# A change to a kernel

A Trainium2 kernel in Tile for eight cores. Each change is traced through the code before it is run; then its result is given, and at the end why.

## The inputs

From the reference program:

~~~python
kernel_name = 'mk_xattn_ffn_d1_seqx_r2_3bedf5'
~~~

The reference program's inputs, by name, type and shape, before any split over the cores:

~~~text
x: bfloat16 [4, 2048, 512]
ctx_1024: bfloat16 [4, 154, 512]
L0_xattn_Wq: bfloat16 [512, 1024]
L0_xattn_Wkv: bfloat16 [512, 2048]
L0_xattn_Wout: bfloat16 [1024, 512]
L0_xattn_bout: bfloat16 [512]
L0_ffn_w1: bfloat16 [2048, 512]
L0_ffn_b1: bfloat16 [2048]
L0_ffn_w2: bfloat16 [512, 2048]
L0_ffn_b2: bfloat16 [512]
L0_ffn_gamma: bfloat16 [512]
L0_ffn_beta: bfloat16 [512]
~~~

## The kernel

This version passes the check below.

~~~python
import contextlib
import concourse.bass as bass
from concourse import mybir
from concourse.libnrt import PhysicalAddress, get_dma_mask_from_physical, logical_to_physical_core_id
from concourse.masks import make_identity
F32 = mybir.dt.float32
BF = mybir.dt.bfloat16
FP16 = mybir.dt.float16
I16 = mybir.dt.int16
ALU = mybir.AluOpType
ACT = mybir.ActivationFunctionType
AX = mybir.AxisListType
D, HID, CTX, INNER = 512, 2048, 154, 1024
HALF = CTX // 2
EPS = 1e-5
GROUP = 256
KD = D // 128
KH = HID // 128
KI = INNER // 128
RANKS = [list(range(8))]
def phys_of(arm, logical):
    return logical_to_physical_core_id(logical, arm.node_id_4, trn_type="TRN2")
def input_shard_spec():
    b = ("core_a", "core_b")
    c = ("core_a", "core_b", "hbm")
    return {
        "x": (b, None, None),
        "ctx_1024": (b, None, None),
        "L0_ffn_w1": (c, None),
        "L0_ffn_w2": (None, c),
    }
def kernel(tc, ins, outs):
    nc = tc.nc
    x, ctx = ins["x"], ins["ctx_1024"]
    wkv, wout, bout = ins["L0_xattn_Wkv"], ins["L0_xattn_Wout"], ins["L0_xattn_bout"]
    w1, b1, w2, b2 = ins["L0_ffn_w1"], ins["L0_ffn_b1"], ins["L0_ffn_w2"], ins["L0_ffn_b2"]
    gamma, beta = ins["L0_ffn_gamma"], ins["L0_ffn_beta"]
    out = outs[0][:, :, :].rearrange("b (s h) n -> s b h n", h=2)
    with contextlib.ExitStack() as es:
        P = lambda name, bufs=1, **k: es.enter_context(tc.tile_pool(name=name, bufs=bufs, **k))
        const = P("const")
        work = P("work", 2)
        grp = P("grp", 2)
        ps = P("ps", 1, space=bass.MemoryType.PSUM)
        pro_stack = contextlib.ExitStack()
        pro = pro_stack.enter_context(tc.tile_pool(name="pro", bufs=1))
        es.enter_context(tc.manual_schedule(engines={mybir.EngineType.Pool, mybir.EngineType.DVE, mybir.EngineType.PE, mybir.EngineType.Activation}))
        odd = nc.scalar.partition_id() % 2
        mine = lambda ap: ap.rearrange("(l h) n -> l (h n)", h=2)[:, bass.ds(odd * D, D)]
        w1s = pro.tile([128, 2, D], BF, name="w1s")
        nc.sync.dma_start(out=w1s[:], in_=w1[:, :].rearrange("(s p) n -> p s n", p=128))
        w2s = pro.tile([128, KD, 256], BF, name="w2s")
        ca = pro.tile([128, 2, D], BF, name="ca")
        nc.sync.dma_start(out=ca[0:HALF, :, :], in_=ctx[0, :, :].rearrange("(p t) n -> p t n", t=2))
        cs = pro.tile([128, D], BF, name="cs")
        nc.scalar.dma_start(out=cs[0:HALF, :], in_=mine(ctx[0, :, :]))
        rows = const.tile([1, D], BF, name="rows")
        b1r = const.tile([KH, 128], BF, name="b1r")
        wv = [pro.tile([128, KD, 512], BF, name=f"wv{i}") for i in range(2)]
        wo = [pro.tile([128, 4, D], BF, name=f"wo{i}") for i in range(2)]
        load_v = lambda i, eng: eng.dma_start(out=wv[i][:], in_=wkv[:, INNER + 512 * i : INNER + 512 * (i + 1)].rearrange("(k p) n -> p k n", p=128))
        load_v(0, nc.sync)
        nc.sync.dma_start(out=b1r[:], in_=b1[:].rearrange("(t p) -> t p", p=128))
        order = (1, 2, 3, 0)
        xs = {g: const.tile([128, 2, D], BF, name=f"xs{g}") for g in order}
        def load_x(g, eng):
            return eng.dma_start(out=xs[g][:], in_=mine(x[0, g * 512 : (g + 1) * 512, :]).rearrange("(t p) n -> p t n", t=2))
        ident = const.tile([128, 128], BF, name="ident")
        make_identity(nc, ident[:])
        ones = const.tile([128, 128], F32, name="ones")
        nc.vector.memset(ones[:], 1.0)
        ones_bf = const.tile([128, 128], BF, name="ones_bf")
        nc.vector.memset(ones_bf[:], 1.0)
        fill = const.tile([128, D], BF, name="fill")
        nc.vector.memset(fill[:], 0.0)
        nhalf = const.tile([128, 2], F32, name="nhalf")
        nc.vector.memset(nhalf[:], -0.5)
        warm = const.tile([128, 2], F32, name="warm")
        nc.scalar.activation(out=warm[:], in_=nhalf[:], func=ACT.Gelu)
        stat = const.tile([128, 2, 8], F32, name="stat")
        w1q = const.tile([128, 2, 8, D], BF, name="w1q")
        w2q = const.tile([128, 2, 8, D], BF, name="w2q")
        part = const.tile([128, 2], F32, name="part")
        junk = pro.tile([128, 2, D], BF, name="junk")
        mcol = const.tile([128, 2], F32, name="mcol")
        sw = const.tile([128, 2], F32, name="sw")
        w1o = pro.tile([128, 2, KD, 128], BF, name="w1o")
        w2o = pro.tile([128, 2, KD, 128], BF, name="w2o")
        gb = const.tile([128, D], BF, name="gb")
        bb = const.tile([128, D], BF, name="bb")
        b2b = const.tile([128, D], BF, name="b2b")
        b1c = const.tile([128, KH], F32, name="b1c")
        tot = const.tile([128, 2], F32, name="tot")
        wp = [None, None]
        w2c = w2s[:].rearrange("p k (s n) -> p s k n", s=2)
        wn = (w1s[:].rearrange("p s (k n) -> p s k n", k=KD), w2c)
        wo_, wq_ = (w1o, w2o), (w1q, w2q)
        def reach(i):
            nc.scalar.activation(out=junk[:], in_=(w1s, w2s)[i][:].rearrange("p a b -> p (a b)").rearrange("p (a b) -> p a b", a=2), func=ACT.Abs, accum_out=part[:, i : i + 1])
            inc = cc.remote_dma_broadcast_einops(stat[:, i], part[:, i : i + 1], remote_sem=cc.sems[3 * i], repeat="R p f -> S p (R f)")
            cc.wait_inc(cc.sems[3 * i], inc, acquire=[stat[:, i]])
        def warm_up(n):
            for _ in range(n):
                nc.tensor.matmul(idle[:], ones_bf[:], fill[:], start=True, stop=True)
        def turn(i):
            wp[i] = ps.tile([128, 2, KD, 128], BF, name="wp", tag=("z", "o")[i], bufs=(3, 2)[i])
            for s in range(2):
                for k in range(KD):
                    nc.tensor.transpose(wp[i][:, s, k, :], wn[i][:, s, k, :], ident[:])
        def total(i):
            mp = ps.tile([128, 8], F32, name="mp", tag="mi", bufs=1)
            nc.tensor.matmul(mp[:], ones[:], stat[:, i], start=True, stop=True)
            nc.vector.tensor_reduce(out=tot[:, i : i + 1], in_=mp[:], axis=AX.X, op=ALU.add)
            nc.vector.tensor_scalar(out=mcol[:, i : i + 1], in0=tot[:, i : i + 1], scalar1=1.0 / (D * HID), scalar2=EPS, op0=ALU.mult, op1=ALU.max)
            nc.vector.reciprocal(out=sw[:, i : i + 1], in_=mcol[:, i : i + 1])
        def ternary(i, s):
            wi = work.tile([128, KD, 128], I16, name="wi")
            nc.vector.tensor_scalar(out=wi[:], in0=wp[i][:, s], scalar1=sw[:, i : i + 1], scalar2=-1.0, op0=ALU.mult, op1=ALU.max)
            nc.vector.tensor_scalar(out=wo_[i][:, s], in0=wi[:], scalar1=1.0, scalar2=None, op0=ALU.min)
            inc = cc.remote_dma_broadcast_einops(wq_[i][:, s], wo_[i][:, s].rearrange("p a b -> p (a b)"), remote_sem=cc.sems[1 + 3 * i + s], repeat="R p f -> S p R f")
            waits.append((1 + 3 * i + s, inc, wq_[i][:, s]))
        idle = ps.tile([128, D], F32, name="idle", tag="z", bufs=3)
        waits = []
        weights = contextlib.ExitStack()
        cc = weights.enter_context(tc.collective(replica_groups=RANKS, shared_outs=[stat[:], w1q[:], w2q[:]], sems=6))
        warm_up(6)
        reach(0)
        load_v(1, nc.scalar)
        nc.scalar.dma_start(out=rows[:], in_=bout[None, :])
        for i in range(2):
            nc.scalar.dma_start(out=wo[i][:], in_=wout[512 * i : 512 * (i + 1), :].rearrange("(k p) n -> p k n", p=128))
        load_x(order[0], nc.scalar)
        for v, dst in ((gamma, gb), (beta, bb)):
            nc.scalar.dma_start(out=dst[:], in_=v[None, :].to_broadcast([128, D]))
        nc.scalar.dma_start(out=w2s[:], in_=w2[:, :].rearrange("(o p) n -> p o n", p=128))
        turn(0)
        mt = ps.tile([128, KD], F32, name="mt", tag="o", bufs=2)
        for k in range(KD):
            for t in range(2):
                nc.tensor.matmul(mt[:, k : k + 1], ca[0:HALF, t, k * 128 : (k + 1) * 128], ones_bf[0:HALF, 0:1], start=t == 0, stop=t == 1)
        cm = pro.tile([128, KD], BF, name="cm")
        nc.vector.tensor_scalar(out=cm[:], in0=mt[:], scalar1=1.0 / CTX, scalar2=None, op0=ALU.mult)
        ct = pro.tile([128, KD, HALF], BF, name="ct")
        warm_up(3)
        cp = ps.tile([128, KD, 80], BF, name="cp", tag="tr", bufs=2)
        for k in range(KD):
            nc.tensor.transpose(cp[:, k, 0:HALF], cs[0:HALF, k * 128 : (k + 1) * 128], ident[:HALF, :HALF])
        nc.vector.tensor_copy(out=ct[:], in_=cp[:, :, 0:HALF])
        vt = pro.tile([128, KI, 128], BF, name="vt")
        vm = pro.tile([128, KI], BF, name="vm")
        vmp = ps.tile([128, KI], F32, name="vmp", tag="o", bufs=2)
        cols_of = lambda n, k: wv[n // 4][:, k, (n % 4) * 128 : (n % 4 + 1) * 128]
        def mean_value(i):
            for n in range(4 * i, 4 * i + 4):
                for k in range(KD):
                    nc.tensor.matmul(vmp[:, n : n + 1], cols_of(n, k), cm[:, k : k + 1], start=k == 0, stop=k == KD - 1)
        def values(i):
            vp = ps.tile([128, 4, HALF], F32, name="vp", tag="tr", bufs=2)
            for j in range(4):
                for k in range(KD):
                    nc.tensor.matmul(vp[:, j, :], cols_of(4 * i + j, k), ct[:, k, :], start=k == 0, stop=k == KD - 1)
            nc.scalar.copy(out=vt[:, 4 * i : 4 * i + 4, 0:HALF], in_=vp[:])
        mean_value(0)
        values(0)
        mean_value(1)
        nc.vector.tensor_copy(out=vm[:], in_=vmp[:])
        total(0)
        ternary(0, 0)
        ternary(0, 1)
        values(1)
        warm_up(1)
        load_x(order[1], nc.scalar)
        up = ps.tile([128, D], F32, name="up", tag="o", bufs=2)
        up1 = ps.tile([128, D], F32, name="up1", tag="z", bufs=3)
        nc.tensor.matmul(up[:], ones_bf[0:1, :], rows[:], start=True, stop=False)
        def mean_out(i, u, stop):
            for n in range(4 * i, 4 * i + 4):
                nc.tensor.matmul(u[:], vm[:, n : n + 1].to_broadcast([128, 128]), wo[i][:, n % 4, :], start=False, stop=stop and n == KI - 1)
        mean_out(0, up, False)
        mean_out(1, up, True)
        b1p = ps.tile([128, KH], BF, name="b1p", tag="mi", bufs=1)
        nc.tensor.transpose(b1p[:], b1r[:], ident[:KH, :KH])
        nc.scalar.copy(out=b1c[:], in_=b1p[:])
        nc.tensor.matmul(up1[:], ones_bf[0:1, :], rows[:], start=True, stop=False)
        mean_out(0, up1, False)
        mean_out(1, up1, False)
        nc.tensor.matmul(up1[:], ident[:], xs[order[0]][:, 1, :], start=False, stop=True)
        nc.gpsimd.tensor_copy(out=vt[:, :, HALF:128], in_=vm[:].unsqueeze(2).to_broadcast([128, KI, 128 - HALF]))
        ub = const.tile([128, D], F32, name="ub")
        ub2 = const.tile([128, D], F32, name="ub2")
        us = const.tile([128, D], F32, name="us")
        def special():
            uq = ps.tile([128, D], F32, name="uq", tag="tr", bufs=2)
            nc.tensor.matmul(uq[:], ones_bf[0:1, :], rows[:], start=True, stop=False)
            for n in range(KI):
                nc.tensor.matmul(uq[:], vt[:, n, :], wo[n // 4][:, n % 4, :], start=False, stop=n == KI - 1)
            return uq
        hq, xb = {}, {}
        def residual(g):
            if g == order[0]:
                nc.gpsimd.tensor_tensor(out=ub2[:], in0=ub[:], in1=b2b[:], op=ALU.add)
            if g == 0:
                nc.gpsimd.tensor_tensor(out=us[:], in0=us[:], in1=b2b[:], op=ALU.add)
            xb[g] = grp.tile([128, 2, D], F32, name="xb", bufs=3)
            for t in range(2):
                nc.gpsimd.tensor_tensor(out=xb[g][:, t, :], in0=xs[g][:, t, :], in1=us[:] if g + t == 0 else ub2[:], op=ALU.add)
        def norm(g, hd_act=False):
            T = range(2)
            first = g == order[0]
            x1 = work.tile([128, 2, D], F32, name="x1")
            st = work.tile([128, 2, 6], F32, name="st")
            mv = work.tile([128, 2, 2], F32, name="mv")
            vv = work.tile([128, 2], F32, name="vv")
            r = work.tile([128, 2], F32, name="r")
            nmr = work.tile([128, 2], F32, name="nmr")
            xh = work.tile([128, 2, D], FP16, name="xh")
            h = work.tile([128, 2, D], FP16, name="y")
            mx = work.tile([128, 2], F32, name="mx")
            inv = work.tile([128, 2], F32, name="inv")
            s = work.tile([128, 2], F32, name="s")
            qi = work.tile([128, 2, D], I16, name="qi")
            hd = work.tile([128, 2, D], BF, name="hd")
            cols = [slice(t, t + 1) for t in T]
            def x1_(t):
                nc.gpsimd.tensor_tensor(out=x1[:, t, :], in0=xs[g][:, t, :], in1=us[:] if g + t == 0 else ub[:], op=ALU.add)
            def bn_(*c):
                for t in c:
                    nc.vector.bn_stats(out=st[:, t, :], in_=x1[:, t, :])
                for t in c:
                    nc.vector.bn_aggr(out=mv[:, t, :], in_=st[:, t, :])
                c = slice(c[0], c[-1] + 1)
                nc.vector.tensor_scalar(out=vv[:, c], in0=mv[:, c, 1], scalar1=1.0 + EPS, scalar2=EPS * EPS, op0=ALU.mult, op1=ALU.add)
                nc.gpsimd.tensor_tensor(out=r[:, c], in0=vv[:, c], in1=nhalf[:, c], op=ALU.pow)
            def nmr_(*c):
                d = slice(c[0], c[-1] + 1)
                nc.vector.scalar_tensor_tensor(out=nmr[:, d], in0=mv[:, d, 0], scalar=-1.0, in1=r[:, d], op0=ALU.mult, op1=ALU.mult)
            def xh_(t):
                if not first:
                    return nc.gpsimd.tensor_scalar(out=xh[:, t, :], in0=x1[:, t, :], scalar1=r[:, cols[t]], scalar2=nmr[:, cols[t]], op0=ALU.mult, op1=ALU.add)
                nc.scalar.activation(out=xh[:, t, :], in_=up1[:], func=ACT.Identity, bias=nmr[:, cols[t]], scale=r[:, cols[t]])
            def y_(t):
                (nc.gpsimd if g == order[1] and t else nc.vector).tensor_tensor(out=h[:, t, :], in0=xh[:, t, :], in1=gb[:], op=ALU.mult)
            def h_(t):
                nc.vector.tensor_tensor(out=h[:, t, :], in0=h[:, t, :], in1=bb[:], op=ALU.add)
            def mx_(t):
                nc.vector.tensor_reduce(out=mx[:, cols[t]], in_=h[:, t, :], axis=AX.X, op=ALU.max, apply_absolute_value=True)
            def inv_(t):
                nc.vector.tensor_scalar(out=inv[:, cols[t]], in0=mx[:, cols[t]], scalar1=EPS, scalar2=1.0 / 127.0, op0=ALU.max, op1=ALU.mult)
            def s_(t):
                nc.vector.reciprocal(out=s[:, cols[t]], in_=inv[:, cols[t]])
            def qi_(t):
                nc.vector.tensor_scalar(out=qi[:, t, :], in0=h[:, t, :], scalar1=s[:, cols[t]], scalar2=127.0, op0=ALU.mult, op1=ALU.min)
            def hd_(t):
                if g == order[1] and t == 0:
                    nc.gpsimd.tensor_scalar(out=hd[:, t, :], in0=qi[:, t, :], scalar1=inv[:, cols[t]], scalar2=1.0, op0=ALU.mult, op1=ALU.mult)
                elif hd_act:
                    nc.scalar.activation(out=hd[:, t, :], in_=qi[:, t, :], func=ACT.Copy, scale=inv[:, cols[t]])
                else:
                    nc.vector.tensor_scalar(out=hd[:, t, :], in0=qi[:, t, :], scalar1=inv[:, cols[t]], scalar2=None, op0=ALU.mult)
            if first:
                nc.vector.tensor_tensor(out=x1[:, 0, :], in0=xs[g][:, 0, :], in1=up[:], op=ALU.add)
                nc.scalar.copy(out=ub[:], in_=up[:])
                bn_(0)
                nc.vector.scalar_tensor_tensor(out=x1[:, 0, :], in0=x1[:, 0, :], scalar=mv[:, 0, 0:1], in1=gb[:], op0=ALU.subtract, op1=ALU.mult)
                nc.vector.scalar_tensor_tensor(out=h[:, 0, :], in0=x1[:, 0, :], scalar=r[:, 0:1], in1=bb[:], op0=ALU.mult, op1=ALU.add)
                nc.vector.bn_stats(out=st[:, 1, :], in_=up1[:])
                nc.vector.bn_aggr(out=mv[:, 1, :], in_=st[:, 1, :])
                nc.vector.tensor_scalar(out=vv[:, 1:2], in0=mv[:, 1:2, 1], scalar1=1.0 + EPS, scalar2=EPS * EPS, op0=ALU.mult, op1=ALU.add)
                nc.gpsimd.tensor_tensor(out=r[:, 1:2], in0=vv[:, 1:2], in1=nhalf[:, 1:2], op=ALU.pow)
                yield
                mx_(0)
                nmr_(1)
                xh_(1)
                inv_(0)
                s_(0)
                qi_(0)
                hd_(0)
                yield hd
                for f in (y_, h_, mx_, inv_, s_, qi_, hd_):
                    f(1)
                yield hd
                return
            for t in T:
                x1_(t)
            yield
            bn_(0, 1)
            yield
            nmr_(0, 1)
            xh_(0)
            yield
            xh_(1)
            yield
            for f, t in ((y_, 0), (h_, 0), (mx_, 0), (y_, 1), (inv_, 0), (h_, 1), (s_, 0), (mx_, 1), (qi_, 0), (inv_, 1), (hd_, 0), (s_, 1), (qi_, 1), (hd_, 1)):
                f(t)
            yield hd
        def to_channels(g, hd, ts=(0, 1), copy=nc.scalar.copy):
            if 0 in ts:
                hq[g] = grp.tile([128, KD, GROUP], BF, name="hq", bufs=2)
            for t in ts:
                tp = ps.tile([128, KD, 128], BF, name="tp", tag="tr", bufs=2)
                for k in range(KD):
                    nc.tensor.transpose(tp[:, k, :], hd[:, t, k * 128 : (k + 1) * 128], ident[:])
                copy(out=hq[g][:, :, t * 128 : (t + 1) * 128], in_=tp[:])
        whole = [(i, 0, GROUP) for i in range(KH)]
        split = [(i, t * 128, t * 128 + 128) for t in range(2) for i in range(6)] + whole[6:]
        def layer1(g, hooks, chunks=whole):
            G = grp.tile([128, KH, GROUP], BF, name="G")
            for n, (i, c0, c1) in enumerate(chunks):
                z = ps.tile([128, D], F32, name="z", tag="z", bufs=3)[:, c0:c1]
                s, r = i // 8, i % 8
                j = 2 * r + s
                for k in range(KD):
                    nc.tensor.matmul(z, w1q[:, s, r, k * 128 : (k + 1) * 128], hq[g][:, k, c0:c1], start=k == 0, stop=k == KD - 1)
                nc.scalar.activation(out=G[:, i, c0:c1], in_=z, func=ACT.Gelu, bias=b1c[:, j : j + 1], scale=mcol[:, 0:1])
                hooks.get(n, lambda: None)()
            return G
        class Quant:
            def __init__(self, G):
                self.G = G
                self.acc = work.tile([128, 4, GROUP], BF, name="acc")
            def absolute(self, dst, c):
                nc.vector.tensor_scalar(out=dst[:].bitcast(I16), in0=self.G[:, c * 4 : c * 4 + 4, :].bitcast(I16), scalar1=0x7FFF, scalar2=None, op0=ALU.bitwise_and)
            def partial(self, *cs):
                for c in cs:
                    ab = self.acc if c == 0 else work.tile([128, 4, GROUP], BF, name="ab")
                    self.absolute(ab, c)
                    if c:
                        nc.vector.tensor_tensor(out=self.acc[:], in0=self.acc[:], in1=ab[:], op=ALU.max)
            def fold(self):
                acc = self.acc
                nc.vector.tensor_tensor(out=acc[:, 0:2, :], in0=acc[:, 0:2, :], in1=acc[:, 2:4, :], op=ALU.max)
                nc.vector.tensor_tensor(out=acc[:, 0, :], in0=acc[:, 0, :], in1=acc[:, 1, :], op=ALU.max)
            def rowmax(self):
                ap_ = ps.tile([128, 2, 128], BF, name="ap_", tag="mi", bufs=1)
                for i in range(2):
                    nc.tensor.transpose(ap_[:, i, :], self.acc[:, 0, i * 128 : (i + 1) * 128], ident[:])
                m2 = work.tile([128, 2], F32, name="m2")
                nc.vector.tensor_reduce(out=m2[:], in_=ap_[:], axis=AX.X, op=ALU.max)
                iv = work.tile([128, 2], F32, name="iv")
                nc.vector.tensor_scalar(out=iv[:], in0=m2[:], scalar1=EPS, scalar2=1.0 / 127.0, op0=ALU.max, op1=ALU.mult)
                self.s2 = work.tile([128, 2], BF, name="s2")
                with nc.allow_low_precision("quant scale, used consistently"):
                    nc.vector.reciprocal(out=self.s2[:], in_=iv[:])
            def scale(self, between=lambda: None):
                self.spread()
                self.multiply(0)
                between()
                for c in range(1, 4):
                    self.multiply(c)
            def spread(self):
                sp = ps.tile([128, 2, 128], F32, name="sp", tag="mi", bufs=1)
                for i in range(2):
                    nc.tensor.matmul(sp[:, i, :], self.s2[:, i : i + 1].to_broadcast([128, 128]), ident[:], start=True, stop=True)
                is2 = work.tile([128, 2], F32, name="is2")
                nc.vector.reciprocal(out=is2[:], in_=self.s2[:])
                self.c2 = work.tile([128, 2], F32, name="c2", bufs=4)
                nc.vector.tensor_scalar(out=self.c2[:], in0=is2[:], scalar1=mcol[:, 1:2], scalar2=None, op0=ALU.mult)
                self.sb = work.tile([128, GROUP], BF, name="sb")
                nc.vector.tensor_copy(out=self.sb[:], in_=sp[:].rearrange("p a b -> p (a b)"))
                self.Q = grp.tile([128, KH, GROUP], BF, name="Q")
            def multiply(self, c, pool=True):
                G4 = self.G[:, c * 4 : c * 4 + 4, :]
                nc.vector.tensor_tensor(out=G4.bitcast(I16), in0=G4, in1=self.sb[:].unsqueeze(1).to_broadcast([128, 4, GROUP]), op=ALU.mult)
                if c < 2:
                    (nc.gpsimd if c == 0 and pool else nc.vector).tensor_copy(out=self.Q[:, c * 4 : c * 4 + 4, :], in_=G4.bitcast(I16))
            def finish(self, cs=(2, 3), width=4):
                for c in cs:
                    for j in range(c * 4, c * 4 + 4, width):
                        nc.scalar.copy(out=self.Q[:, j : j + width, :], in_=self.G[:, j : j + width, :].bitcast(I16))
        w2f = w2q[:].rearrange("p s r n -> p (s r) n")
        def layer2(g, q, t, hooks={}, c0=0, c1=D):
            o = ps.tile([128, D], F32, name="o", tag="o", bufs=2)
            for j in range(KH):
                nc.tensor.matmul(o[:, c0:c1], q.Q[:, j, t * 128 : (t + 1) * 128], w2f[:, j, c0:c1], start=j == 0, stop=j == KH - 1)
                hooks.get(j, lambda: None)()
            nc.vector.scalar_tensor_tensor(out=ev[:, g, 0, t, c0:c1], in0=o[:, c0:c1], scalar=q.c2[:, t : t + 1], in1=xb[g][:, t, c0:c1], op0=ALU.mult, op1=ALU.add)
        def send(piece, g, t0, t1, c0=0, c1=D):
            flat = lambda a: a.rearrange("p t n -> p (t n)") if t1 - t0 > 1 else a[:, 0]
            recv = cc.sems[piece]
            for arm in tc.SwitchCoreId([mybir.EngineType.Pool, mybir.EngineType.SP], n=256):
                rank = arm.logical % 8
                base = arm.logical - rank
                root = phys_of(arm, base)
                if rank == 0:
                    if piece == 0:
                        cc.wait_entry_barrier(synchronizes=[])
                    total = 0
                    for r in range(1, 8):
                        total += get_dma_mask_from_physical(phys_of(arm, base + r), root).bit_count()
                    cc.wait_inc(recv, total, acquire=[ev[:, g, :, t0:t1, c0:c1]])
                    for t in range(t0, t1):
                        r0 = g * 256 + t * 128
                        for h in range(2):
                            nc.sync.dma_start(out=out[r0 : r0 + 128, :, h, c0:c1], in_=ev[:, g, h::2, t, c0:c1])
                else:
                    pa = PhysicalAddress.from_phys(root)
                    cc.remote_dma(
                        flat(ev[:, g, rank, t0:t1, c0:c1]), flat(ev[:, g, 0, t0:t1, c0:c1]),
                        remote_sem=recv, pid=pa.pnc, routing_id=pa.rid,
                        dma_engine_mask=get_dma_mask_from_physical(phys_of(arm, base + rank), root))
        g0, g1, g2, g3 = order
        n0, n1, n2, n3 = (norm(g, i > 1) for i, g in enumerate(order))
        next(n0)
        uq = special()
        reach(1)
        turn(1)
        hd0 = next(n0)
        for g in order[2:]:
            load_x(g, nc.scalar)
        nc.scalar.dma_start(out=b2b[:], in_=b2[None, :].to_broadcast([128, D]))
        to_channels(g0, hd0, [0])
        nc.scalar.copy(out=us[:], in_=uq[:])
        next(n0)
        next(n1)
        def arrive(k=None):
            for _ in range(k or len(waits)):
                k, inc, dst = waits.pop(0)
                cc.wait_inc(cc.sems[k], inc, acquire=[dst])
        def second_shard():
            arrive(1)
            next(n1)
            next(n1)
            ternary(1, 0)
            box.update(h=next(n1))
            ternary(1, 1)
            arrive()
            weights.close()
        box = {}
        def run(*fs):
            return lambda: [f() for f in fs]
        step = lambda n: lambda: next(n)
        warm_up(2)
        arrive(1)
        G = layer1(g0, {
            3: lambda: to_channels(g0, hd0, [1]), 4: step(n1), 5: lambda: total(1), 9: second_shard,
            19: lambda: to_channels(g1, box["h"])}, split)
        next(n2)
        residual(g0)
        q0 = Quant(G)
        q0.partial(0, 1, 2)
        q0.partial(3)
        q0.fold()
        pro_stack.close()
        evp = P("evp")
        ev = evp.tile([128, 4, 8, 2, D], BF, name="ev")
        G = layer1(g1, {6: run(q0.rowmax, step(n2)), 8: lambda: q0.scale(run(step(n2), step(n2)))})
        q0.finish(width=2)
        next(n3)
        residual(g1)
        hd2 = next(n2)
        q1 = Quant(G)
        q1.partial(0, 1)
        cc = es.enter_context(tc.collective(replica_groups=RANKS, shared_outs=[ev[:]], sems=9))
        layer2(g0, q0, 0)
        q1.partial(2, 3)
        q1.fold()
        next(n3)
        layer2(g0, q0, 1, {5: lambda: to_channels(g2, hd2)})
        send(0, g0, 0, 2)
        G = layer1(g2, {5: q1.rowmax, 7: lambda: q1.scale(run(step(n3), step(n3)))})
        q1.finish()
        residual(g2)
        hd3 = next(n3)
        q2 = Quant(G)
        q2.partial(0, 1)
        layer2(g1, q1, 0)
        q2.partial(2, 3)
        q2.fold()
        layer2(g1, q1, 1, {3: lambda: to_channels(g3, hd3)})
        residual(g3)
        send(1, g1, 0, 2)
        G = layer1(g3, {2: q2.rowmax, 5: q2.scale})
        q2.finish()
        q3 = Quant(G)
        q3.partial(0, 1, 2, 3)
        q3.fold()
        layer2(g2, q2, 0, {10: q3.rowmax, 15: q3.spread})
        send(2, g2, 0, 1)
        early = [{0: run(*[lambda c=c: q3.multiply(c, False) for c in range(3)])}, {0: run(lambda: q3.multiply(3), q3.finish)}]
        piece = 3
        for g, q, t, cuts in ((g2, q2, 1, (0, 256, D)), (g3, q3, 0, (0, 256, D)), (g3, q3, 1, (0, 256, D))):
            for c0, c1 in zip(cuts, cuts[1:]):
                layer2(g, q, t, early.pop(0) if early else {}, c0, c1)
                send(piece, g, t, t + 1, c0, c1)
                piece += 1
~~~

## The check

Each version is built for the chip and then run in the instruction-level simulator with its race detector on. The run must end, and the outputs must be finite and agree with the reference within bounds. A version can fail by a data race, a semaphore race, a deadlock, NaN or inf, wrong values, a read of memory that it has not written, or a refusal by the build. The simulator fills memory that was never written with NaN and refuses most reads of bytes that still belong to an earlier tile. Tile gives a tile its slot at its first write; tiles of one tag take their slots in the order in which the code first writes them, while other ready work may be reordered; a deadlock over slots is found when the kernel is built. The race detector takes semaphore waits and drains, with what follows from them, as order. Queue order serves between TensorE's matmuls and transposes, except in the row-tile case below; on another engine it does not order a compute instruction's write after an earlier compute instruction's read, whatever the distance. It also counts as data races, when nothing orders them, two engines on one PSUM bank and 32-partition quadrant, reads included; two matmuls from different row tiles of one tiling mode into one bank and quadrant; and two Pool instructions in which different Q7 cores both read or both write the same 16 partitions, the cores being counted from each operand's start partition. A wait on an engine's compute instruction covers its earlier compute instructions. Most reads of SBUF or PSUM bytes last written under another tensor's name are refused, padding included.

## Change 1, to the kernel above

~~~diff
--- before.py
+++ after.py
@@ -284,6 +284,19 @@
                 x1_(t)
             yield
             bn_(0, 1)
+            if g == order[1]:
+                nc.vector.scalar_tensor_tensor(out=x1[:, 0, :], in0=x1[:, 0, :], scalar=mv[:, 0, 0:1], in1=gb[:], op0=ALU.subtract, op1=ALU.mult)
+                nmr_(1)
+                nc.vector.scalar_tensor_tensor(out=h[:, 0, :], in0=x1[:, 0, :], scalar=r[:, 0:1], in1=bb[:], op0=ALU.mult, op1=ALU.add)
+                xh_(1)
+                y_(1)
+                for f, t in ((mx_, 0), (inv_, 0), (s_, 0), (qi_, 0), (hd_, 0)):
+                    f(t)
+                yield
+                for f in (h_, mx_, inv_, s_, qi_, hd_):
+                    f(1)
+                yield hd
+                return
             yield
             nmr_(0, 1)
             xh_(0)
@@ -301,18 +314,69 @@
                 for k in range(KD):
                     nc.tensor.transpose(tp[:, k, :], hd[:, t, k * 128 : (k + 1) * 128], ident[:])
                 copy(out=hq[g][:, :, t * 128 : (t + 1) * 128], in_=tp[:])
-        whole = [(i, 0, GROUP) for i in range(KH)]
-        split = [(i, t * 128, t * 128 + 128) for t in range(2) for i in range(6)] + whole[6:]
-        def layer1(g, hooks, chunks=whole):
+        def chunk(g, z, i, c0=0, c1=GROUP):
+            for k in range(KD):
+                nc.tensor.matmul(z, w1q[:, i // 8, i % 8, k * 128 : (k + 1) * 128], hq[g][:, k, c0:c1], start=k == 0, stop=k == KD - 1)
+        def gelu(G, z, i, c0=0, c1=GROUP):
+            j = 2 * (i % 8) + i // 8
+            nc.scalar.activation(out=G[:, i, c0:c1], in_=z, func=ACT.Gelu, bias=b1c[:, j : j + 1], scale=mcol[:, 0:1])
+        def bank():
+            return ps.tile([128, D], F32, name="z", tag="z", bufs=3)
+        def layer1(g, hooks, lag=0, pack=0):
             G = grp.tile([128, KH, GROUP], BF, name="G")
-            for n, (i, c0, c1) in enumerate(chunks):
-                z = ps.tile([128, D], F32, name="z", tag="z", bufs=3)[:, c0:c1]
-                s, r = i // 8, i % 8
-                j = 2 * r + s
-                for k in range(KD):
-                    nc.tensor.matmul(z, w1q[:, s, r, k * 128 : (k + 1) * 128], hq[g][:, k, c0:c1], start=k == 0, stop=k == KD - 1)
-                nc.scalar.activation(out=G[:, i, c0:c1], in_=z, func=ACT.Gelu, bias=b1c[:, j : j + 1], scale=mcol[:, 0:1])
-                hooks.get(n, lambda: None)()
+            acts = []
+            for i in range(KH):
+                if i % 2 or i == 0 or i >= pack:
+                    z, at = bank(), 0
+                chunk(g, z[:, at : at + GROUP], i)
+                acts.append((z[:, at : at + GROUP], i))
+                at += GROUP
+                while len(acts) > (lag if i + 1 < pack else 0):
+                    gelu(G, *acts.pop(0))
+                hooks.get(i, lambda: None)()
+            return G
+        def layer1_first(g, second, hooks):
+            G = grp.tile([128, KH, GROUP], BF, name="G")
+            lo, hi = slice(0, 128), slice(128, 256)
+            z = {}
+            for cs in ((0,), (1, 2), (3, 4), (5, 6), (7, 8)):
+                zb = bank()
+                for n, i in enumerate(cs):
+                    z[i] = zb[:, n * GROUP : (n + 1) * GROUP]
+                    chunk(g, z[i][:, lo], i, 0, 128)
+                    if i == 5:
+                        second()
+                if cs[0] < 5:
+                    for i in cs:
+                        gelu(G, z[i][:, lo], i, 0, 128)
+            hooks[0]()
+            acts = []
+            def emit(lag):
+                while len(acts) > lag:
+                    gelu(G, *acts.pop(0))
+            halves = ((0, 1), (2, 3, 4))
+            for n in range(2):
+                for i in halves[n]:
+                    if i == halves[n][0]:
+                        zb = bank()
+                    zi = zb[:, 128 * (i - halves[n][0]) :][:, lo]
+                    chunk(g, zi, i, 128, 256)
+                    acts.append((zi, i, 128, 256))
+                emit(0)
+                cs = ((5, 6), (7, 8))[n]
+                for i in cs:
+                    chunk(g, z[i][:, hi], i, 128, 256)
+                    acts.append((z[i], i))
+                emit(0)
+            hooks[1]()
+            for cs in ((9, 10), (11, 12), (13, 14), (15,)):
+                zb = bank()
+                for n, i in enumerate(cs):
+                    zi = zb[:, n * GROUP : (n + 1) * GROUP]
+                    chunk(g, zi, i)
+                    acts.append((zi, i))
+                emit(2 if i < 15 else 0)
+                hooks.get(i, lambda: None)()
             return G
         class Quant:
             def __init__(self, G):
@@ -418,8 +482,7 @@
                 cc.wait_inc(cc.sems[k], inc, acquire=[dst])
         def second_shard():
             arrive(1)
-            next(n1)
-            next(n1)
+            total(1)
             ternary(1, 0)
             box.update(h=next(n1))
             ternary(1, 1)
@@ -431,9 +494,8 @@
         step = lambda n: lambda: next(n)
         warm_up(2)
         arrive(1)
-        G = layer1(g0, {
-            3: lambda: to_channels(g0, hd0, [1]), 4: step(n1), 5: lambda: total(1), 9: second_shard,
-            19: lambda: to_channels(g1, box["h"])}, split)
+        G = layer1_first(g0, lambda: to_channels(g0, hd0, [1]), {
+            0: step(n1), 1: second_shard, 14: lambda: to_channels(g1, box["h"])})
         next(n2)
         residual(g0)
         q0 = Quant(G)
@@ -443,19 +505,22 @@
         pro_stack.close()
         evp = P("evp")
         ev = evp.tile([128, 4, 8, 2, D], BF, name="ev")
-        G = layer1(g1, {6: run(q0.rowmax, step(n2)), 8: lambda: q0.scale(run(step(n2), step(n2)))})
+        G = layer1(g1, {6: q0.rowmax, 8: run(q0.scale, step(n2))}, lag=1, pack=8)
         q0.finish(width=2)
+        q1 = Quant(G)
+        q1.partial(0)
+        next(n2)
+        next(n2)
+        q1.partial(1)
+        hd2 = next(n2)
         next(n3)
         residual(g1)
-        hd2 = next(n2)
-        q1 = Quant(G)
-        q1.partial(0, 1)
         cc = es.enter_context(tc.collective(replica_groups=RANKS, shared_outs=[ev[:]], sems=9))
         layer2(g0, q0, 0)
         q1.partial(2, 3)
         q1.fold()
         next(n3)
-        layer2(g0, q0, 1, {5: lambda: to_channels(g2, hd2)})
+        layer2(g0, q0, 1, {8: lambda: to_channels(g2, hd2)})
         send(0, g0, 0, 2)
         G = layer1(g2, {5: q1.rowmax, 7: lambda: q1.scale(run(step(n3), step(n3)))})
         q1.finish()
~~~

### Trace

1. The hunks, in order.
   - `norm`: a branch for `g == order[1]` after `bn_(0, 1)`. It touches x1, h, nmr, xh, mx, inv, s, qi, hd, and leaves one yield before the one that gives `hd`.
   - `chunk`, `gelu`, `bank`: layer 1 split into helpers, tag "z", bufs 3.
   - `layer1`: gains `lag` and `pack`, with two 256-column chunks per bank when packed.
   - `layer1_first`: new order of half and whole chunks for g0, with hooks 0, 1 and 14.
   - `second_shard`: the two `next(n1)` calls go, and `total(1)` enters after `arrive(1)`.
   - The call for g0 uses `layer1_first`. The call for g1 uses `lag=1, pack=8`.
   - After it, n2's steps and `q1.partial` are moved. The `to_channels(g2, hd2)` hook moves from 5 to 8.

2. The count of `n1` steps. The first `next(n1)` runs `x1_` for both t. Hook 0 runs `bn_(0, 1)` and the new branch as far as `hd_(0)`. `second_shard` then gets `hd` from `box.update(h=next(n1))`, after `h_`, `mx_`, `inv_`, `s_`, `qi_`, `hd_` for t=1. Three nexts meet three yields, so `box["h"]` is the tile.

3. Operands of the new branch. `x1[:, 0, :]` is rewritten in place by VectorE after `bn_stats` has read it, and Tile tracks that dependency. The second `scalar_tensor_tensor` needs `r[:, 0:1]`, written by the Pool `pow` in `bn_`. `nmr_(1)` forms slice 1:2, and `xh_(1)` runs on Pool from `x1[:, 1, :]`, which the in-place op leaves alone. `y_(1)` is on Pool and reads the xh that Pool wrote at the same partitions, so each core reads its own 16. `h[:, 0, :]` is written before `mx_(0)`. All operands are SBUF and the dtypes match those of the g0 branch, so this place holds.

4. Can the "z" slots deadlock in `layer1_first`? Call the slots A, B, C. Chunk 0 takes A, (1, 2) B, (3, 4) C, each with its gelus issued. (5, 6) takes A after gelu 0 and (7, 8) takes B after gelus 1 and 2; both stay open. The bank for hi halves (0, 1) takes C after gelus 3 and 4. Then the hi halves of 5 and 6 go into A, and `emit(0)` issues their gelus. The bank for (2, 3, 4) takes A after those, and 7, 8 finish in B. Next, (9, 10) takes C, (11, 12) B, (13, 14) A. Before (11, 12) is written, the gelus of 7 and 8 have been issued. `emit(2)` leaves (9, 10) pending when (11, 12) is written, and issues 9 and 10 afterwards; (13, 14) takes A, whose gelus 2, 3, 4 were issued by `emit(0)`. Chunk 15 takes C after 9 and 10. No write waits for a gelu written later on ACT.

5. Does a second group in one bank destroy the first? Each `chunk` is four consecutive matmuls with `start` at k=0, and no other group in that bank is open between. The Trainium skill's PSUM page says `first_mm` clears bits, not data, so lo columns 0–127 of chunk 5 survive the start of chunk 6 and of its own hi half. `gelu` on `z[5]` then reads all 256 columns. Each bank is a single tile, and Tile orders a PE write against an ACT read of one bank. This closes.

6. `layer1` packed: i=0 opens a bank, i=1 opens another, i=2 joins at 256, i=3 opens; pairs (1, 2), (3, 4), (5, 6), then 7 alone and 8 onwards alone. After i=2 gelu 1 is issued, after i=6 gelu 5, after i=7 both 6 and 7. All 16 G rows are written, and `at` is always set before use. With `pack=0` every i opens a bank.

7. The weights each chunk reads, and the wait that covers them. `chunk` reads `w1q[:, i // 8, i % 8, ...]`. `ternary(0, s)` broadcasts into `wq_[0][:, s]`, that is `w1q[:, s]`, with semaphore `1 + s`: semaphore 1 for shard 0, semaphore 2 for shard 1. The queue `waits` starts (1, 2). The `arrive(1)` before layer 1 pops semaphore 1 and acquires `w1q[:, 0]` only. The `arrive(1)` in `second_shard` pops semaphore 2 and acquires `w1q[:, 1]`.

8. Is every i of 8 or more behind that second arrive? The first loop runs `(7, 8)` as its last tuple: for i=8, `chunk(g, z[i][:, lo], i, 0, 128)` reads `w1q[:, 1, 0, 0:512]`, as 8 // 8 = 1 and 8 % 8 = 0. This precedes both `hooks[0]()` and `hooks[1]()`. The hi half of 8, in the n=1 trip, also precedes `hooks[1]()`, which is `second_shard`. Before the change the hook sat at n=9, while `split` placed i=8 at n=14 (12 half entries, then 6, 7, 8), so the arrive came first.

9. Could another edge order those reads after the remote write? Shard 1 of row r=0 is written by rank 0's broadcast DMA. The only completion the receiver sees is semaphore 2. Semaphore 1 counts shard 0's transfers alone, and the Trainium skill's DMA page says nothing orders DMAs except a completion semaphore. `reach(1)` waits on semaphore 3, tied to `stat[:, 1]`; its sender issues a reduction of w2s and does not wait for the w1 shard to land. `cc.wait_inc(..., acquire=[dst])` comes later in the code than PE's reads, so Tile at most places the acquire after them. On PE the matmuls keep written order, with `manual_schedule` covering PE. Nothing joins the incoming write to the eight matmuls of chunk 8.

10. What a run shows. `ternary(0, 1)` is issued directly after `ternary(0, 0)`, and nine half chunks precede chunk 8, with the `special` matrix work before them. The data may well have landed by then, giving right values, but the two accesses are still unordered. If it has not landed, the bytes are NaN or unwritten.

11. Remaining places. `total(1)` after `arrive(1)` still precedes `ternary(1, 0)`, which needs `sw[:, 1:2]`. Tag "mi" is written by mp, b1p, mp, then `ap_` and `sp` by turns, in that order. n2 gets its x1 step, then one `step(n2)` in hook 8, two nexts, and the one returning `hd2`: five yields, five nexts. `q1.partial(0)`, `(1)`, `(2, 3)` cover all four quarters before `fold`. `to_channels(g2, hd2)` at j=8 precedes `layer1(g2)`. These hold.

12. Forecast. The fault of step 8 is present on every schedule and core: PE reads `w1q[:, 1, 0]` with no wait on semaphore 2 while a remote DMA writes it. The race detector should report it as a data race. An unwritten or NaN read is the lesser possibility, should the broadcast be late.

Verdict before the run: it fails with a data race (chance of passing: 5 in 100).

### Result

The version failed with a data race.

~~~text
concourse.bass_interp.WorkerRaceCondition: Worker process crashed during simulation: 1 (exit code 1), 2 (exit code 1)
Worker 1 raised bass_rust.RaceCondition: Multi-core race on w1q_148: prior op issued by core 0, current op issued by core 0 (detected on core 0)
READ(w1q_148) without proper synchronization with prior op WRITE(w1q_148) that updates collective_2_88 to 2, but this READ only waited on collective_2_88 >= 0.
Prior Instruction I-278 :  PL RemoteDMABroadcastHostgenTriggerAnt wait:S[DVE_88]>=14 out=[dt.bfloat16@w1q_148_set+4096:[[8192, 128], [1, 4096]]] in=[dt.bfloat16@w1o_154_set+512:[[1024, 128], [1, 512]]] contiguous_bytes=1024 remote_sem=103 remote_sem_name=collective_2_88 local_sem_update=SyncUpdate(sync_type='semaphore', id=125, ant_name='DMAHOSTGEN3_88', update_mode='sem-add-imm', update_value=16, update_reg=None) src_stride_d=0 src_stride_i=262144 src_stride_j=0 dst_stride_s=1024 dst_stride_i=262144 dst_stride_j=0 dim_i=128 dim_j=1 dst_shared=False cce=0 cce_dtype=0 replica_group_size=8 port_ [cut]
Current Instruction I-4857 :  PE Ldweights wait:S[DMAHOSTGEN3_88]>=16 in=[dt.bfloat16@w1q_148_set+4096:[[8192, 128], [1, 128]]] tile_size=(128, 128) tile_position=(0, 0)  layer=timed_kernel
Prior Instruction Traceback:
File "kernel.py", line 169, in kernel
ternary(0, 1)
File "kernel.py", line 120, in ternary
inc = cc.remote_dma_broadcast_einops(wq_[i][:, s], wo_[i][:, s].rearrange("p a b -> p (a b)"), remote_sem=cc.sems[1 + 3 * i + s], repeat="R p f -> S p R f")
~~~

## Trying a fix

Step 8 found it. The message's I-4857 reads w1q_148_set+4096, `w1q[:, 1, 0]`, for chunk 8, against I-278 of `ternary(0, 1)`, having waited only on collective_2_88 >= 0. A repair must declare `cc.sems[2]` before chunk 8; the `arrive` before `layer1_first` can.

~~~diff
--- before.py
+++ after.py
@@ -482,5 +482,4 @@
                 cc.wait_inc(cc.sems[k], inc, acquire=[dst])
         def second_shard():
-            arrive(1)
             total(1)
             ternary(1, 0)
@@ -494,5 +493,5 @@
         step = lambda n: lambda: next(n)
         warm_up(2)
-        arrive(1)
+        arrive(2)
         G = layer1_first(g0, lambda: to_channels(g0, hd0, [1]), {
             0: step(n1), 1: second_shard, 14: lambda: to_channels(g1, box["h"])})
~~~

`waits` holds exactly semaphores 1 and 2 at that point, so `arrive(2)` declares both and every shard 1 read, both halves of chunk 8 included, waits. The declaration holds no engine, and `ternary(0, 1)` was issued on each core before PE's chunk 8, so no cycle arises. `second_shard` still finds semaphores 4 and 5 for its final `arrive()`. The remaining risk is a second fault in the new bank packing or the `norm` branch, which the race hid. Chance of passing: 86 in 100.

The patched version passed the check.

The pass confirms that `cc.sems[2]`, declared before `layer1_first`, orders both halves of chunk 8; the patched version was not run on a chip. The patch cures the fault and keeps the new chunk order. `arrive(2)` stands earlier than shard 1 needs, but it acquires only `w1q[:, 1]` for semaphore 2 and holds no engine. A declaration just before the low half of chunk 8 would also do. No hunk was tested alone.

## Why change 1 failed

`cc.wait_inc` holds no engine by itself here: it makes this core's later accesses of the acquired buffer wait for the count. That is settled from the tools' source. Before the change, `second_shard` ran at n=9 and chunk 8 came at n=14, which protected its reads.

A chip is exposed too. The printed read waits only for the send's local semaphore. On the other cores `w1q[:, 1, 0]` comes from core 0, and no printed wait covers its arrival. The Trainium skill's DMA page leaves only the completion semaphore as order. No run shown here tells whether old bytes would be read.

The trace in hindsight. The forecast was right, and by the true cause. Steps 7 and 8 decided it, and the message bears both out.

Step 10 is false in "nine half chunks precede chunk 8": before its low half come chunks 0 to 7, eight. The slip does not touch the finding. Step 4's slot letters after (7, 8) are loose: the gelus of the high halves of 0 and 1, in C, are issued before those of 5 and 6, in A, so the bank for (2, 3, 4) need not wait for A. Its conclusion that no write waits for a later gelu holds either way.

Step 9 leaves out the wait that the read did carry, `DMAHOSTGEN3_88` at 16, which is the send's local count and does not show that a peer's push has landed.

The result settles step 9's doubt whether another edge orders the read: the detector accepted none. Steps 3 to 6 and 11 drew no complaint in the patched version. The trace named no second fault, and the passing run showed none.

To carry over. When a change reorders chunks of a buffer filled by remote pushes, find for each shard the first read in code order and check that the `cc.wait_inc` acquiring that shard is written before it.
